# A change to a kernel

A Trainium2 kernel in raw Bass. Each change is traced through the code before it is run; then its result is given, and at the end why.

## The inputs

The reference program's inputs, by name, type and shape:

~~~text
x: float32 [3125, 32]
src: int32 [50000]
dst: int32 [50000]
edge_attr_16: float32 [50000, 16]
edge_attr_4: float32 [50000, 4]
edge_attr_8: float32 [50000, 8]
L0_gnn_W1m: float32 [80, 64]
L0_gnn_b1m: float32 [64]
L0_gnn_W2m: float32 [64, 32]
L0_gnn_b2m: float32 [32]
L0_gnn_W1u: float32 [64, 64]
L0_gnn_b1u: float32 [64]
L0_gnn_W2u: float32 [64, 32]
L0_gnn_b2u: float32 [32]
L1_gnn_fc_w1: float32 [8, 256]
L1_gnn_fc_w2: float32 [256, 256]
~~~

## The kernel

This version passes the check below. Parts that the changes do not touch are left out, as marked.

~~~python
from contextlib import ExitStack
import numpy as np
import concourse.bass as bass
from concourse import mybir
ALU = mybir.AluOpType
ACT = mybir.ActivationFunctionType
AX_X = mybir.AxisListType.X
F32 = mybir.dt.float32
BF16 = mybir.dt.bfloat16
I32 = mybir.dt.int32
P = 128
N, D = 3125, 32
E = 50000
TILES = 4
GE = TILES * P
NG = -(-E // GE)
EP = NG * GE
DEF, DEA, DES = 16, 4, 8
WIN = P - DEF
NO_DST = 1 << 20
OFF_TABLE = 3200
NB = -(-(OFF_TABLE + WIN) // P)
NT = NB * P
HB = NB // 2
DH = 64
HID = 256
MUL = 8
NCH = -(-NT // 512)
SLOTS = 4
LEAD = 2
ROUNDS = (NG - LEAD) // SLOTS
SPLIT = 3
KS = SPLIT * SPLIT * DES
EC = EP // 16
EPS = 1e-5
HSCALE = float(np.sqrt(2.0) / (np.sqrt(DES) * np.sqrt(HID)))
OSCALE = float(1.0 / np.sqrt(E / N))
C_S = float(np.sqrt(1.0 / 128.0)) * HSCALE * OSCALE
C_V = float(np.sqrt(3.0 / 128.0) / np.sqrt(3.0)) * HSCALE * OSCALE
C_S3 = C_S / float(np.sqrt(3.0))
MAX_SWEEPS = -(-N // WIN)
# ... lines 42 to 51 left out
    def count(self, more):
        return self.p * NG + self.i * SLOTS + (self.c + 1 + more)
    def filled(self, each):
        uses = len(range(self.slot, NG, SLOTS))
        return self.p * (uses * each) + self.i * each + (self.c // SLOTS + 1) * each
def sweep(eng, p, step, drain):
    for c in range(LEAD):
        step(Group(p, 0, c))
    with eng.Fori(0, ROUNDS) as i:
        for c in range(LEAD, LEAD + SLOTS):
            step(Group(p, i, c))
    drain(Group(p, 0, NG))
def gnn_program(nc, x_t, x_rows, src_g, dst_row, dst_tiles, ef_t, sh_tiles, es_t,
                W1m, b1m, W2m_t, b2m, W1u, b1u, W2u, b2u, fc_w1, fc_w2, fold_rows, out):
    with ExitStack() as ctx:
        def sb(name, shape, dt=F32):
            return ctx.enter_context(nc.sbuf_tensor(name, shape, dt))
        def sem(name):
            return ctx.enter_context(nc.semaphore(name))
        def sems(name):
            return [sem(f"{name}{s}") for s in range(SLOTS)]
        src_table = nc.dram_tensor("src_table", [NT, DH], F32).ap()
        dst_table = nc.dram_tensor("dst_table", [NT, DH], F32).ap()
        x1_table = nc.dram_tensor("x1_table", [NT, D], F32).ap()
        es_stack = nc.dram_tensor("es_stack", [KS, EP], BF16).ap()
        range_rows = nc.dram_tensor("range_rows", [NG, 2], I32).ap()
        upd_hid = sb("upd_hid", [DH + 1, NT])
        xt1 = upd_hid
        upd_in = sb("upd_in", [P, NT])
        sums1 = sb("sums1", [P, NT])
        tables = sb("tables", [P, 2, NB, DH])
        x_nm = sb("x_nm", [P, NB, D])
        y = sb("y", [P, NB, D])
        yy = sb("yy", [P, NB, D])
        total = sb("total", [P, NB])
        squares = sb("squares", [P, NB])
        eps = sb("eps", [P, 1])
        std = sb("std", [P, NB])
        rstd = sb("rstd", [P, NB])
        x1 = sb("x1", [P, NB, D])
        out_sb = sb("out_sb", [P, NB, D])
        w_tab = sb("w_tab", [D + 1, 2 * DH])
        w_msg_t = sb("w_msg_t", [D, DH + 1])
        w_upd_a = sb("w_upd_a", [D, DH])
        w_upd = sb("w_upd", [P, DH])
        b_upd = sb("b_upd", [DH, 1])
        w_out = sb("w_out", [DH + 1, D])
        w1s = sb("w1s", [KS, HID], BF16)
        w1f = sb("w1f", [DES, HID])
        w1p = [sb(f"w1p{n}", [DES, HID], BF16) for n in range(SPLIT)]
        w2 = sb("w2", [P, 2, HID])
        fold = sb("fold", [P, D])
# ... lines 104 to 124 left out
        es = sb("es", [P, EC])
        esp = [sb(f"esp{n}", [P, EC], BF16) for n in range(SPLIT)]
# ... lines 127 to 143 left out
        pa = sb("pa", [P, TILES, 2 * MUL * MUL])
        pv = sb("pv", [P, TILES, 4, MUL * MUL])
        msg = [sb(f"msg{b}", [P, TILES, 2 * D]) for b in range(2)]
        x1_by_i = sb("x1_by_i", [P, NB, D])
        big = [ctx.enter_context(nc.psum_tensor(f"big{n}", [P, 1024], F32)) for n in range(3)]
        small = [ctx.enter_context(nc.psum_tensor(f"small{n}", [P, 512], F32)) for n in range(2)]
        banks = [b[:, 512 * h:512 * h + 512] for b in big for h in range(2)] + [s[:, :] for s in small]
# ... lines 151 to 153 left out
        x_in, tab_w, upd_w, dst_grouped, dst_by_tile, es_loaded, mlp1_w, sh_loaded = (
            sem(n) for n in ("x_in", "tab_w", "upd_w", "dst_grouped", "dst_by_tile", "es_loaded", "mlp1_w",
                             "sh_loaded"))
        cleared, nodes_in, ef_w, iotas, table_ps, table_act, table_dve = (
            sem(n) for n in ("cleared", "nodes_in", "ef_w", "iotas", "table_ps", "table_act", "table_dve"))
        src_table_out, dst_table_out, ranges_set, ranges_out, range_row_in, range_all_in = (
            sem(n) for n in ("src_table_out", "dst_table_out", "ranges_set", "ranges_out", "range_row_in",
                             "range_all_in"))
        sweeps_set, windows_set, es_cast, es_rest, es_parts_out, w1_parts, w1_stacked = (
            sem(n) for n in ("sweeps_set", "windows_set", "es_cast", "es_rest", "es_parts_out", "w1_parts",
                             "w1_stacked"))
        dve_chain = sem("dve_chain")
        window_base, sh_scaled, hot_away, vec_feats, vec_prods, vec_sums, scaled_feats = (
            sem(n) for n in ("window_base", "sh_scaled", "hot_away", "vec_feats", "vec_prods", "vec_sums",
                             "scaled_feats"))
        shifted = sem("shifted")
        tab_zero, scal_feats, indices_seen = sem("tab_zero"), sem("scal_feats"), sem("indices_seen")
        src_in, dstb_in, pre_in, gathered0, es_landed, gathered1 = (
            sems(n) for n in ("src_in", "dstb_in", "pre_in", "gathered0", "es_landed", "gathered1"))
        src1_in = sems("src1_in")
        hot_ready, pre_mm, pre_sum, relu0, seg0, added0 = (
            sem(n) for n in ("hot_ready", "pre_mm", "pre_sum", "relu0", "seg0", "added0"))
        upd_mm, upd_w_mm, upd_w_set, upd_relu, y_mm, centred, squared, var_set, std_set, x1_set, x1_out = (
            sem(n) for n in ("upd_mm", "upd_w_mm", "upd_w_set", "upd_relu", "y_mm", "centred", "squared", "var_set", "std_set", "x1_set",
                             "x1_out"))
        hid_mm, relu1, w_mm, prods, hot1, msgs, seg1, added1 = (
            sem(n) for n in ("hid_mm", "relu1", "w_mm", "prods", "hot1", "msgs", "seg1", "added1"))
        fold_mm, out_set, out_done = (sem(n) for n in ("fold_mm", "out_set", "out_done"))
        block = ctx.enter_context(nc.Block())
        @block.sync
        def _(sp):
            sp.dma_start(dst_g[:, :], dst_row.rearrange("(g e) -> g e", g=NG)).then_inc(dst_grouped, 16)
            sp.dma_start(xt1[0:D + 1, :], x_t).then_inc(x_in, 16)
            sp.dma_start(dst_l[:, :, :].rearrange("p g t -> p (g t)"), dst_tiles).then_inc(dst_by_tile, 16)
            sp.wait_ge(ranges_set, 2)
            sp.dma_start(range_rows, ranges[:, :]).then_inc(ranges_out, 16)
# ... lines 190 to 197 left out
            def load0(g):
                sp.wait_ge(pre_sum, g.count(0))
                sp.dma_start(src_i[g.slot][:, :], src_g[bass.ds(g.at, 1), :, :].rearrange("a p t -> (a p) t")).then_inc(src_in[g.slot], 16)
                sp.dma_start(dst_b[g.slot][:, :],
                             dst_row[bass.ds(g.at * GE, GE)].partition_broadcast(P)).then_inc(dstb_in[g.slot], 16)
                sp.dma_start(hot_t[g.slot][WIN:P, :], ef_t[:, bass.ds(g.at * GE, GE)]).then_inc(pre_in[g.slot], 16)
                first = sp.value_load(base_at[0:1, bass.ds(g.at, 1)], min_val=0, max_val=OFF_TABLE)
                sp.dma_start(d_win[g.slot][0:WIN, :], dst_table[bass.ds(first, WIN), :]).then_inc(pre_in[g.slot], 16)
            sp.wait_ge(dst_table_out, 16)
            with sp.Fori(0, n_sweeps) as p:
                sp.wait_ge(windows_set, p + 1)
                sweep(sp, p, load0, lambda g: None)
            sp.wait_ge(es_parts_out, 16 * SPLIT * SPLIT)
            def load1(g):
                sp.wait_ge(msgs, g.count(0))
                sp.dma_start(src_i1[g.slot][:, :], src_g[bass.ds(g.at, 1), :, :].rearrange("a p t -> (a p) t")).then_inc(src1_in[g.slot], 16)
                sp.dma_start(es_in[g.slot][:, :], es_stack[:, bass.ds(g.at * GE, GE)]).then_inc(es_landed[g.slot], 16)
# ... lines 215 to 224 left out
        def _(pool):
            pool.iota(iota_i[:, :], [[1, P]], base=0, channel_multiplier=0).then_inc(iotas, 1)
            pool.iota(part_i[:, :], [[0, 1]], base=0, channel_multiplier=1).then_inc(iotas, 1)
            pool.wait_ge(iotas, 2)
            for n, (rows, value) in enumerate(((w_upd[DH:P - D, :], 0.0), (upd_in[0:P - D, :], 0.0), (sums1[:, :], 0.0),
                                               (upd_hid[DH:DH + 1, :], 1.0))):
                pool.memset(rows, value).then_inc(cleared, 1)
                pool.wait_ge(cleared, n + 1)
            pool.wait_ge(sweeps_set, 1)
            n_sweeps = pool.value_load(sweeps[0:1, 0:1], min_val=1, max_val=MAX_SWEEPS)
# ... lines 235 to 257 left out
        def _(pe):
            pe.wait_ge(x_in, 16)
            pe.wait_ge(tab_w, 48)
            pe.wait_ge(tab_zero, 1)
            xt_by_b = xt1[0:D + 1, :].rearrange("k (p b) -> k b p", b=NB)
            for c in range(NCH):
                for b in range(4 * c, min(4 * c + 4, NB)):
                    k = b - 4 * c
                    mm = pe.matmul(banks[c][:, k * P:(k + 1) * P], xt_by_b[:, b, :], w_tab[:, :],
                                   start=True, stop=True)
                mm.then_inc(table_ps, 1)
            pe.wait_ge(upd_w, 16 * 8)
            pe.matmul(banks[7][0:DH + 1, 0:DH], w_msg_t[:, :], w_upd_a[:, :], start=True, stop=True).then_inc(upd_w_mm, 1)
            pe.wait_ge(sweeps_set, 1)
            n_sweeps = pe.value_load(sweeps[0:1, 0:1], min_val=1, max_val=MAX_SWEEPS)
            pe.wait_ge(table_act, NCH // 2)
            pe.wait_ge(table_dve, NCH - NCH // 2)
            pe.wait_ge(upd_w_set, 1)
            pe.wait_ge(ef_w, 16 * SLOTS)
            def pre_products(g):
                pe.wait_ge(pre_in[g.slot], g.filled(32))
                pe.wait_ge(hot_ready, g.count(0))
                pe.wait_ge(pre_sum, g.count(SLOTS - 2))
                for t in range(TILES):
                    mm = pe.matmul(pre_ps[g.slot % 2][:, t * DH:(t + 1) * DH], hot_t[g.slot][:, t * P:(t + 1) * P],
                                   d_win[g.slot][:, :], start=True, stop=True)
                mm.then_inc(pre_mm, 1)
# ... lines 285 to 298 left out
            with pe.Fori(0, n_sweeps) as p:
                sweep(pe, p, step0, drain0)
            pe.wait_ge(added0, n_sweeps * NG + 2)
            pe.wait_ge(nodes_in, 32)
            pe.wait_ge(cleared, 4)
            for c in range(NCH):
                w = min(512, NT - 512 * c)
                pe.matmul(banks[c][0:DH, 0:w], w_upd[:, :], upd_in[:, 512 * c:512 * c + w],
                          start=True, stop=True).then_inc(upd_mm, 1)
            pe.wait_ge(upd_relu, NCH)
            hid_by_b = upd_hid[:, :].rearrange("k (p b) -> k b p", b=NB)
            for h in range(2):
                for b in range(HB):
                    mm = pe.matmul(small[h][:, b * D:(b + 1) * D], hid_by_b[:, h * HB + b, :], w_out[:, :],
                                   start=True, stop=True)
                mm.then_inc(y_mm, 1)
            pe.wait_ge(w1_stacked, 16 * SPLIT * SPLIT)
            pe.wait_ge(mlp1_w, 16 * 4)
            def hidden1(g):
                pe.wait_ge(es_landed[g.slot], g.filled(16))
                pe.wait_ge(relu1, g.count(0))
                for c in range(2):
                    mm = pe.matmul(hid_ps[:, c * GE:(c + 1) * GE], w1s[:, c * P:(c + 1) * P], es_in[g.slot][:, :],
                                   start=True, stop=True)
                mm.then_inc(hid_mm, 1)
# ... lines 324 to 351 left out
            pe.wait_ge(added1, n_sweeps * NG + 2)
            sums_by_b = sums1[:, :].rearrange("k (p b) -> k b p", b=NB)
            for h in range(2):
                for b in range(HB):
                    mm = pe.matmul(banks[h][:, b * D:(b + 1) * D], sums_by_b[:, h * HB + b, :], fold[:, :],
                                   start=True, stop=True)
                mm.then_inc(fold_mm, 1)
        @block.scalar
        def _(act):
            act.dma_start(w_tab[0:D, 0:DH], W1m[0:D, :]).then_inc(tab_w, 16)
            act.dma_start(w_tab[0:D, DH:2 * DH], W1m[D:2 * D, :]).then_inc(tab_w, 16)
            act.dma_start(w_tab[D:D + 1, 0:DH], b1m.rearrange("(a n) -> a n", a=1)).then_inc(tab_w, 16)
            act.dma_start(w_msg_t[:, 0:DH], W2m_t).then_inc(upd_w, 16)
            act.dma_start(w_msg_t[:, DH:DH + 1], b2m.rearrange("(n a) -> n a", a=1)).then_inc(upd_w, 16)
            act.dma_start(w_upd_a[:, :], W1u[D:2 * D, :]).then_inc(upd_w, 16)
            act.dma_start(b_upd[:, :], b1u.rearrange("(n a) -> n a", a=1)).then_inc(upd_w, 16)
            act.dma_start(w_out[0:DH, :], W2u).then_inc(upd_w, 16)
            act.dma_start(w_out[DH:DH + 1, :], b2u.rearrange("(a n) -> a n", a=1)).then_inc(upd_w, 16)
            act.dma_start(w_upd[P - D:P, :], W1u[0:D, :]).then_inc(upd_w, 16)
            for c in range(1, NCH, 2):
                act.wait_ge(table_ps, c + 1)
                nb = min(4, NB - 4 * c)
                act.activation(tables[:, :, 4 * c:4 * c + nb, :],
                               banks[c][:, 0:nb * P].rearrange("p (b h f) -> p h b f", h=2, f=DH),
                               ACT.Copy).then_inc(table_act, 1)
            act.wait_ge(table_act, NCH // 2)
            act.wait_ge(table_dve, NCH - NCH // 2)
            act.dma_start(src_table.rearrange("(p b) f -> p (b f)", b=NB),
                          tables[:, 1, :, :].rearrange("p b f -> p (b f)")).then_inc(src_table_out, 16)
            act.dma_start(dst_table.rearrange("(p b) f -> p (b f)", b=NB),
                          tables[:, 0, :, :].rearrange("p b f -> p (b f)")).then_inc(dst_table_out, 16)
            act.dma_start(es[:, :], es_t).then_inc(es_loaded, 16)
            act.dma_start(sh[:, :, :].rearrange("p t k -> p (t k)"), sh_tiles).then_inc(sh_loaded, 16)
            act.dma_start(upd_in[P - D:P, :], x_t[0:D, :]).then_inc(nodes_in, 16)
            act.dma_start(x_nm[:, :, :].rearrange("p b f -> p (b f)"), x_rows).then_inc(nodes_in, 16)
            act.dma_start(fold[:, :], fold_rows).then_inc(upd_w, 16)
            w2_rows = fc_w2.rearrange("(c p) n -> p c n", c=2)
            act.dma_start(w1f[:, :], fc_w1).then_inc(mlp1_w, 16)
            act.dma_start(w2[:, :, 0:64], w2_rows[:, :, 64:128]).then_inc(mlp1_w, 16)
            act.dma_start(w2[:, :, 64:128], w2_rows[:, :, 0:64]).then_inc(mlp1_w, 16)
            act.dma_start(w2[:, :, 128:256], w2_rows[:, :, 128:256]).then_inc(mlp1_w, 16)
            act.wait_ge(cleared, 4)
            act.wait_ge(upd_w_mm, 1)
            act.activation(w_upd[0:DH + 1, :], banks[7][0:DH + 1, 0:DH], ACT.Copy).then_inc(upd_w_set, 1)
            act.wait_ge(es_loaded, 16)
            for n in range(SPLIT):
                if n:
                    act.wait_ge(es_rest, n)
                act.activation(esp[n][:, :], es[:, :], ACT.Copy).then_inc(es_cast, 1)
            act.wait_ge(es_cast, SPLIT)
            for j in range(SPLIT):
                for i in range(SPLIT):
                    r = (j * SPLIT + i) * DES
                    act.dma_start(es_stack[r:r + DES, :].rearrange("f (c e) -> (f c) e", e=EC),
                                  esp[i][:, :]).then_inc(es_parts_out, 16)
            act.wait_ge(w1_parts, 3)
            for j in range(SPLIT):
                for i in range(SPLIT):
                    r = (j * SPLIT + i) * DES
                    act.dma_start(w1s[r:r + DES, :], w1p[j][:, :]).then_inc(w1_stacked, 16)
            act.wait_ge(sh_loaded, 16)
            act.activation(sh8[:, :, 0:1], sh[:, :, 0:1], ACT.Copy, scale=C_S).then_inc(sh_scaled, 1)
            act.activation(sh8[:, :, 1:DEA], sh[:, :, 1:DEA], ACT.Copy, scale=C_S3).then_inc(sh_scaled, 1)
# ... lines 415 to 421 left out
            with act.Fori(0, n_sweeps) as p:
                sweep(act, p, relu_0, lambda g: None)
            for c in range(NCH):
                w = min(512, NT - 512 * c)
                act.wait_ge(upd_mm, c + 1)
                act.activation(upd_hid[0:DH, 512 * c:512 * c + w], banks[c][0:DH, 0:w], ACT.Relu,
                               bias=b_upd[:, :]).then_inc(upd_relu, 1)
            def norm_parts(turn):
                for h in range(2):
                    half = slice(h * HB, (h + 1) * HB)
                    act.wait_ge(centred, 2 * turn + h + 1)
                    act.activation(y[:, half, :], yy[:, half, :], ACT.Square).then_inc(squared, 1)
                for h in range(2):
                    half = slice(h * HB, (h + 1) * HB)
                    act.wait_ge(var_set, 2 * turn + h + 1)
                    act.activation(std[:, half], squares[:, half], ACT.Sqrt, scale=1.0 / D,
                                   bias=eps[:, :]).then_inc(std_set, 1)
            norm_parts(0)
            act.wait_ge(x1_set, 1)
            act.dma_start(x1_table.rearrange("(p b) f -> p (b f)", b=NB),
                          x1_by_i[:, :, :].rearrange("p b f -> p (b f)")).then_inc(x1_out, 16)
            def relu_1(g):
                act.wait_ge(hid_mm, g.count(0))
                act.wait_ge(w_mm, g.count(0))
                act.activation(hid1[g.slot % 2][:, :, :].rearrange("p c e -> p (c e)"), hid_ps[:, :],
                               ACT.Relu).then_inc(relu1, 1)
# ... lines 448 to 472 left out
        def _(dve):
            done = [0]
            def link(ins):
                done[0] += 1
                ins.then_inc(dve_chain, 1)
                dve.wait_ge(dve_chain, done[0])
# ... lines 479 to 486 left out
            dve.wait_ge(iotas, 2)
            dve.tensor_copy(iota[:, :], iota_i[:, :])
            link(dve.tensor_copy(part[:, :], part_i[:, :]))
            def evacuate(c):
                dve.wait_ge(table_ps, c + 1)
                nb = min(4, NB - 4 * c)
                dve.tensor_copy(tables[:, :, 4 * c:4 * c + nb, :],
                                banks[c][:, 0:nb * P].rearrange("p (b h f) -> p h b f", h=2, f=DH)).then_inc(table_dve, 1)
            for c in range(0, NCH, 2):
                evacuate(c)
            dve.wait_ge(range_row_in, 16)
            link(dve.tensor_tensor(spans[:, :], range_row[:, :, 1], range_row[:, :, 0], ALU.subtract))
            link(dve.tensor_reduce(span[:, :], spans[:, :], AX_X, ALU.max))
            link(dve.tensor_scalar(reached[:, :], iota[0:1, 0:MAX_SWEEPS], float(WIN), span[:, 0:1], ALU.mult, ALU.is_le))
            link(dve.tensor_reduce(windows[:, :], reached[:, :], AX_X, ALU.add))
            dve.tensor_copy(sweeps[:, :], windows[:, :]).then_inc(sweeps_set, 1)
            dve.wait_ge(range_all_in, 16)
            dve.wait_ge(dst_by_tile, 16)
            def set_windows(sweep_no):
                if not isinstance(sweep_no, int):
                    dve.wait_ge(shifted, sweep_no)
                dve.tensor_scalar(base[:, :], range_all[:, :, 0], shift[:, 0:1], None, ALU.add).then_inc(window_base, 1)
                dve.wait_ge(window_base, sweep_no + 1)
                dve.tensor_scalar(node_of[:, :], base[:, :], part[:, 0:1], None, ALU.add)
                dve.tensor_scalar(base_at[:, :], base[0:1, :], float(OFF_TABLE), None, ALU.min)
                first = base[:, :, None].to_broadcast([P, NG, TILES])
                dve.tensor_tensor(rel[:, :, :], dst_l[:, :, :], first, ALU.subtract)
                dve.tensor_tensor(neg_rel[:, :, :], first, dst_l[:, :, :], ALU.subtract).then_inc(windows_set, 1)
                dve.wait_ge(windows_set, sweep_no + 1)
                dve.tensor_scalar(shift[:, :], shift[:, :], float(WIN), None, ALU.add).then_inc(shifted, 1)
            set_windows(0)
            for s, n in ((pre_sum, SLOTS), (added0, 2), (seg0, 2), (relu1, 1), (prods, 2), (msgs, SLOTS),
                         (added1, 2), (w_mm, 2), (seg1, SLOTS), (hot1, 1)):
                dve.sem_inc(s, n)
            link(dve.memset(hid[0][:, :, :], 1.0))
            link(dve.memset(hid[1][:, :, :], 1.0))
            for n in range(SPLIT - 1):
                dve.wait_ge(es_cast, n + 1)
                dve.tensor_tensor(es[:, :], es[:, :], esp[n][:, :], ALU.subtract).then_inc(es_rest, 1)
            dve.wait_ge(mlp1_w, 16 * 4)
            for n in range(SPLIT):
                dve.tensor_copy(w1p[n][:, :], w1f[:, :]).then_inc(w1_parts, 1)
                if n < SPLIT - 1:
                    dve.wait_ge(w1_parts, n + 1)
                    link(dve.tensor_tensor(w1f[:, :], w1f[:, :], w1p[n][:, :], ALU.subtract))
            n_sweeps = dve.value_load(sweeps[0:1, 0:1], min_val=1, max_val=MAX_SWEEPS)
            def one_hots(g):
                dve.wait_ge(dstb_in[g.slot], g.filled(16))
                dve.tensor_scalar(hot_t[g.slot][0:WIN, :], dst_b[g.slot][0:WIN, :], node_of[0:WIN, bass.ds(g.at, 1)], None,
# ... lines 536 to 566 left out
                set_windows(g.p + 1)
            with dve.Fori(0, n_sweeps) as p:
                sweep(dve, p, step0, next0)
            def layernorm(src, src_ready, res, turn, normed):
                halves = [slice(h * HB, (h + 1) * HB) for h in range(2)]
                steps = []
                for h, half in enumerate(halves):
                    dve.wait_ge(src_ready, h + 1)
                    steps.append(dve.tensor_tensor(y[:, half, :], src[h][:, 0:HB * D].rearrange("p (b f) -> p b f", f=D),
                                                   res[:, half, :], ALU.add))
                    link(steps[-1])
                    link(dve.tensor_reduce(total[:, half], y[:, half, :], AX_X, ALU.add))
                    dve.scalar_tensor_tensor(out=yy[:, half, :], in0=total[:, half, None].to_broadcast([P, HB, D]),
                                             scalar=-1.0 / D, in1=y[:, half, :], op0=ALU.mult,
                                             op1=ALU.add).then_inc(centred, 1)
                for h, half in enumerate(halves):
                    dve.wait_ge(squared, 2 * turn + h + 1)
                    dve.tensor_reduce(squares[:, half], y[:, half, :], AX_X, ALU.add).then_inc(var_set, 1)
                for h, half in enumerate(halves):
                    dve.wait_ge(std_set, 2 * turn + h + 1)
                    link(dve.reciprocal(rstd[:, half], std[:, half]))
                    last = normed(half, rstd[:, half])
                return last
            def to_x1_by_i(half, r):
                dve.tensor_tensor(x1_by_i[:, half, 0:MUL], yy[:, half, 0:MUL], r[:, :, None].to_broadcast([P, HB, MUL]),
                                  ALU.mult)
                return dve.tensor_tensor(x1_by_i[:, half, MUL:D].rearrange("p b (i u) -> p b u i", i=3),
                                         yy[:, half, MUL:D].rearrange("p b (u i) -> p b u i", i=3),
                                         r[:, :, None, None].to_broadcast([P, HB, MUL, 3]), ALU.mult)
            layernorm(small, y_mm, x_nm, 0, to_x1_by_i).then_inc(x1_set, 1)
            dve.tensor_tensor(x1[:, :, :], yy[:, :, :], rstd[:, :, None].to_broadcast([P, NB, D]), ALU.mult)
            link(dve.memset(shift[:, :], 0.0))
            set_windows(n_sweeps + 1)
            dve.wait_ge(sh_scaled, 3)
# ... lines 601 to 648 left out
            with dve.Fori(0, n_sweeps) as p:
                sweep(dve, p, step1, drain1)
            def to_out(half, r):
                return dve.tensor_tensor(out_sb[:, half, :], yy[:, half, :], r[:, :, None].to_broadcast([P, HB, D]), ALU.mult)
            layernorm(banks, fold_mm, x1, 1, to_out).then_inc(out_set, 1)
def kernel(x, src, dst, edge_attr_16, edge_attr_4, edge_attr_8, L0_gnn_W1m, L0_gnn_b1m, L0_gnn_W2m, L0_gnn_b2m,
           L0_gnn_W1u, L0_gnn_b1u, L0_gnn_W2u, L0_gnn_b2u, L1_gnn_fc_w1, L1_gnn_fc_w2):
    import concourse.bacc as bacc
    from concourse.bass_utils import run_bass_kernel_spmd
    def padded(a, rows, fill=0):
        a = np.asarray(a)
        full = np.full((rows,) + a.shape[1:], fill, a.dtype)
        full[:a.shape[0]] = a
        return full
    xp = padded(x, NT)
    dp = padded(dst, EP, NO_DST)
    fold = np.zeros((2, 2 * D, D), np.float32)
    for w in range(MUL):
        fold[:, w, w] = 1
        for i in range(3):
            fold[:, [(2 + i) * MUL + w, (5 + i) * MUL + w], MUL + 3 * w + i] = 1
    arrays = {
        "x_t": np.concatenate([xp.T, np.ones((1, NT), xp.dtype)]),
        "x_rows": xp.reshape(P, NB * D),
        "src_g": np.ascontiguousarray(padded(src, EP).reshape(NG, TILES, P).transpose(0, 2, 1)),
        "dst_row": dp,
        "dst_tiles": np.ascontiguousarray(dp.reshape(NG * TILES, P).T),
# ... lines 676 to 678 left out
        "W1m": np.asarray(L0_gnn_W1m), "b1m": np.asarray(L0_gnn_b1m),
        "W2m_t": np.ascontiguousarray(np.asarray(L0_gnn_W2m).T), "b2m": np.asarray(L0_gnn_b2m),
        "W1u": np.asarray(L0_gnn_W1u), "b1u": np.asarray(L0_gnn_b1u),
        "W2u": np.asarray(L0_gnn_W2u), "b2u": np.asarray(L0_gnn_b2u),
        "fc_w1": np.asarray(L1_gnn_fc_w1), "fc_w2": np.asarray(L1_gnn_fc_w2),
        "fold_rows": fold.reshape(P, D),
    }
    nc = bacc.Bacc("TRN2", target_bir_lowering=False, num_devices=1)
    ins = {n: nc.dram_tensor(f"in_{n}", a.shape, mybir.dt.from_np(a.dtype), kind="ExternalInput").ap()
           for n, a in arrays.items()}
    out = nc.dram_tensor("out_x", (N, D), F32, kind="ExternalOutput").ap()
# ... lines 690 to 693 left out
~~~

## The check

Each version is built for the chip and then run in the instruction-level simulator with its race detector on. The run must end, and the outputs must be finite and agree with the reference within bounds. A version can fail by a data race, a semaphore race, a deadlock, NaN or inf, wrong values, a read of memory that it has not written, or a refusal by the build. The simulator fills memory that was never written with NaN and refuses most reads of bytes that still belong to an earlier tile.

## Change 1, to the kernel above

~~~diff
--- before.py
+++ after.py
@@ -25,7 +25,10 @@
 DH = 64
 HID = 256
 MUL = 8
-NCH = -(-NT // 512)
+QUADS = P // D
+QP = P // QUADS
+HALF = HB * QP
+NCH = NT // 2 // HALF
 SLOTS = 4
 LEAD = 2
 ROUNDS = (NG - LEAD) // SLOTS
@@ -75,8 +78,8 @@
         x1_table = nc.dram_tensor("x1_table", [NT, D], F32).ap()
         es_stack = nc.dram_tensor("es_stack", [KS, EP], BF16).ap()
         range_rows = nc.dram_tensor("range_rows", [NG, 2], I32).ap()
-        upd_hid = sb("upd_hid", [DH + 1, NT])
-        xt1 = upd_hid
+        upd_hid = sb("upd_hid", [P, NT // 2])
+        xt1 = sb("xt1", [D + 1, NT])
         upd_in = sb("upd_in", [P, NT])
         sums1 = sb("sums1", [P, NT])
         tables = sb("tables", [P, 2, NB, DH])
@@ -84,6 +87,7 @@
         y = sb("y", [P, NB, D])
         yy = sb("yy", [P, NB, D])
         total = sb("total", [P, NB])
+        x_cen = sb("x_cen", [P, NB, D])
         squares = sb("squares", [P, NB])
         eps = sb("eps", [P, 1])
         std = sb("std", [P, NB])
@@ -94,8 +98,10 @@
         w_msg_t = sb("w_msg_t", [D, DH + 1])
         w_upd_a = sb("w_upd_a", [D, DH])
         w_upd = sb("w_upd", [P, DH])
-        b_upd = sb("b_upd", [DH, 1])
-        w_out = sb("w_out", [DH + 1, D])
+        b_upd = sb("b_upd", [P, 1])
+        w_out = sb("w_out", [P, D])
+        w_mean = sb("w_mean", [P, 1])
+        b_out = sb("b_out", [P, D])
         w1s = sb("w1s", [KS, HID], BF16)
         w1f = sb("w1f", [DES, HID])
         w1p = [sb(f"w1p{n}", [DES, HID], BF16) for n in range(SPLIT)]
@@ -144,7 +150,6 @@
         pa = sb("pa", [P, TILES, 2 * MUL * MUL])
         pv = sb("pv", [P, TILES, 4, MUL * MUL])
         msg = [sb(f"msg{b}", [P, TILES, 2 * D]) for b in range(2)]
-        x1_by_i = sb("x1_by_i", [P, NB, D])
         big = [ctx.enter_context(nc.psum_tensor(f"big{n}", [P, 1024], F32)) for n in range(3)]
         small = [ctx.enter_context(nc.psum_tensor(f"small{n}", [P, 512], F32)) for n in range(2)]
         banks = [b[:, 512 * h:512 * h + 512] for b in big for h in range(2)] + [s[:, :] for s in small]
@@ -154,8 +159,8 @@
         x_in, tab_w, upd_w, dst_grouped, dst_by_tile, es_loaded, mlp1_w, sh_loaded = (
             sem(n) for n in ("x_in", "tab_w", "upd_w", "dst_grouped", "dst_by_tile", "es_loaded", "mlp1_w",
                              "sh_loaded"))
-        cleared, nodes_in, ef_w, iotas, table_ps, table_act, table_dve = (
-            sem(n) for n in ("cleared", "nodes_in", "ef_w", "iotas", "table_ps", "table_act", "table_dve"))
+        cleared, nodes_in, ef_w, iotas, table_ps, table_dve = (
+            sem(n) for n in ("cleared", "nodes_in", "ef_w", "iotas", "table_ps", "table_dve"))
         src_table_out, dst_table_out, ranges_set, ranges_out, range_row_in, range_all_in = (
             sem(n) for n in ("src_table_out", "dst_table_out", "ranges_set", "ranges_out", "range_row_in",
                              "range_all_in"))
@@ -167,7 +172,7 @@
             sem(n) for n in ("window_base", "sh_scaled", "hot_away", "vec_feats", "vec_prods", "vec_sums",
                              "scaled_feats"))
         shifted = sem("shifted")
-        tab_zero, scal_feats, indices_seen = sem("tab_zero"), sem("scal_feats"), sem("indices_seen")
+        tab_zero, scal_feats, indices_seen, w_out_set, w1_in = (sem(n) for n in ("tab_zero", "scal_feats", "indices_seen", "w_out_set", "w1_in"))
         src_in, dstb_in, pre_in, gathered0, es_landed, gathered1 = (
             sems(n) for n in ("src_in", "dstb_in", "pre_in", "gathered0", "es_landed", "gathered1"))
         src1_in = sems("src1_in")
@@ -179,11 +184,12 @@
         hid_mm, relu1, w_mm, prods, hot1, msgs, seg1, added1 = (
             sem(n) for n in ("hid_mm", "relu1", "w_mm", "prods", "hot1", "msgs", "seg1", "added1"))
         fold_mm, out_set, out_done = (sem(n) for n in ("fold_mm", "out_set", "out_done"))
+        table_parts = [(h, f) for t in (1, 0) for h in range(2) for f in (2 * t, 2 * t + 1)]
         block = ctx.enter_context(nc.Block())
         @block.sync
         def _(sp):
+            sp.dma_start(xt1[:, :], x_t).then_inc(x_in, 16)
             sp.dma_start(dst_g[:, :], dst_row.rearrange("(g e) -> g e", g=NG)).then_inc(dst_grouped, 16)
-            sp.dma_start(xt1[0:D + 1, :], x_t).then_inc(x_in, 16)
             sp.dma_start(dst_l[:, :, :].rearrange("p g t -> p (g t)"), dst_tiles).then_inc(dst_by_tile, 16)
             sp.wait_ge(ranges_set, 2)
             sp.dma_start(range_rows, ranges[:, :]).then_inc(ranges_out, 16)
@@ -201,12 +207,21 @@
                 sp.dma_start(dst_b[g.slot][:, :],
                              dst_row[bass.ds(g.at * GE, GE)].partition_broadcast(P)).then_inc(dstb_in[g.slot], 16)
                 sp.dma_start(hot_t[g.slot][WIN:P, :], ef_t[:, bass.ds(g.at * GE, GE)]).then_inc(pre_in[g.slot], 16)
+                if g.c < LEAD:
+                    sp.wait_ge(dst_table_out, 16)
                 first = sp.value_load(base_at[0:1, bass.ds(g.at, 1)], min_val=0, max_val=OFF_TABLE)
                 sp.dma_start(d_win[g.slot][0:WIN, :], dst_table[bass.ds(first, WIN), :]).then_inc(pre_in[g.slot], 16)
-            sp.wait_ge(dst_table_out, 16)
             with sp.Fori(0, n_sweeps) as p:
                 sp.wait_ge(windows_set, p + 1)
                 sweep(sp, p, load0, lambda g: None)
+            sp.wait_ge(es_cast, SPLIT)
+            sp.wait_ge(w1_parts, SPLIT)
+            for j in range(SPLIT):
+                for i in range(SPLIT):
+                    r = (j * SPLIT + i) * DES
+                    sp.dma_start(es_stack[r:r + DES, :].rearrange("f (c e) -> (f c) e", e=EC),
+                                 esp[i][:, :]).then_inc(es_parts_out, 16)
+                    sp.dma_start(w1s[r:r + DES, :], w1p[j][:, :]).then_inc(w1_stacked, 16)
             sp.wait_ge(es_parts_out, 16 * SPLIT * SPLIT)
             def load1(g):
                 sp.wait_ge(msgs, g.count(0))
@@ -226,9 +241,8 @@
             pool.iota(iota_i[:, :], [[1, P]], base=0, channel_multiplier=0).then_inc(iotas, 1)
             pool.iota(part_i[:, :], [[0, 1]], base=0, channel_multiplier=1).then_inc(iotas, 1)
             pool.wait_ge(iotas, 2)
-            for n, (rows, value) in enumerate(((w_upd[DH:P - D, :], 0.0), (upd_in[0:P - D, :], 0.0), (sums1[:, :], 0.0),
-                                               (upd_hid[DH:DH + 1, :], 1.0))):
-                pool.memset(rows, value).then_inc(cleared, 1)
+            for n, rows in enumerate((w_upd[DH:P - D, :], upd_in[0:P - D, :], sums1[:, :])):
+                pool.memset(rows, 0.0).then_inc(cleared, 1)
                 pool.wait_ge(cleared, n + 1)
             pool.wait_ge(sweeps_set, 1)
             n_sweeps = pool.value_load(sweeps[0:1, 0:1], min_val=1, max_val=MAX_SWEEPS)
@@ -259,19 +273,18 @@
             pe.wait_ge(x_in, 16)
             pe.wait_ge(tab_w, 48)
             pe.wait_ge(tab_zero, 1)
-            xt_by_b = xt1[0:D + 1, :].rearrange("k (p b) -> k b p", b=NB)
-            for c in range(NCH):
-                for b in range(4 * c, min(4 * c + 4, NB)):
-                    k = b - 4 * c
-                    mm = pe.matmul(banks[c][:, k * P:(k + 1) * P], xt_by_b[:, b, :], w_tab[:, :],
-                                   start=True, stop=True)
+            xt_by_b = xt1[:, :].rearrange("k (p b) -> k b p", b=NB)
+            for k, (h, f) in enumerate(table_parts):
+                for q in range(QUADS):
+                    mm = pe.matmul(banks[k][q * QP:(q + 1) * QP, 0:HALF], w_tab[:, f * D:(f + 1) * D],
+                                   xt_by_b[:, h * HB:(h + 1) * HB, q * QP:(q + 1) * QP], start=True, stop=True)
                 mm.then_inc(table_ps, 1)
-            pe.wait_ge(upd_w, 16 * 8)
-            pe.matmul(banks[7][0:DH + 1, 0:DH], w_msg_t[:, :], w_upd_a[:, :], start=True, stop=True).then_inc(upd_w_mm, 1)
+            pe.wait_ge(upd_w, 16 * 9)
+            pe.wait_ge(table_dve, 1)
+            pe.matmul(banks[0][0:DH + 1, 0:DH], w_msg_t[:, :], w_upd_a[:, :], start=True, stop=True).then_inc(upd_w_mm, 1)
             pe.wait_ge(sweeps_set, 1)
             n_sweeps = pe.value_load(sweeps[0:1, 0:1], min_val=1, max_val=MAX_SWEEPS)
-            pe.wait_ge(table_act, NCH // 2)
-            pe.wait_ge(table_dve, NCH - NCH // 2)
+            pe.wait_ge(table_dve, len(table_parts))
             pe.wait_ge(upd_w_set, 1)
             pe.wait_ge(ef_w, 16 * SLOTS)
             def pre_products(g):
@@ -299,21 +312,24 @@
             with pe.Fori(0, n_sweeps) as p:
                 sweep(pe, p, step0, drain0)
             pe.wait_ge(added0, n_sweeps * NG + 2)
-            pe.wait_ge(nodes_in, 32)
-            pe.wait_ge(cleared, 4)
+            pe.wait_ge(nodes_in, 48)
+            pe.wait_ge(cleared, 3)
             for c in range(NCH):
-                w = min(512, NT - 512 * c)
-                pe.matmul(banks[c][0:DH, 0:w], w_upd[:, :], upd_in[:, 512 * c:512 * c + w],
-                          start=True, stop=True).then_inc(upd_mm, 1)
+                for k in range(2):
+                    mm = pe.matmul(banks[c][k * DH:(k + 1) * DH, 0:HALF], w_upd[:, :],
+                                   upd_in[:, (k * NCH + c) * HALF:(k * NCH + c + 1) * HALF], start=True, stop=True)
+                mm.then_inc(upd_mm, 1)
+            pe.wait_ge(w_out_set, 1)
             pe.wait_ge(upd_relu, NCH)
-            hid_by_b = upd_hid[:, :].rearrange("k (p b) -> k b p", b=NB)
             for h in range(2):
-                for b in range(HB):
-                    mm = pe.matmul(small[h][:, b * D:(b + 1) * D], hid_by_b[:, h * HB + b, :], w_out[:, :],
-                                   start=True, stop=True)
+                for q in range(QUADS):
+                    rows = slice(q // 2 * DH, (q // 2 + 1) * DH)
+                    hid_by_b = upd_hid[rows, :].rearrange("k (p b) -> k b p", b=NB)
+                    mm = pe.matmul(small[h][q * QP:(q + 1) * QP, 0:HALF], w_out[rows, :],
+                                   hid_by_b[:, h * HB:(h + 1) * HB, q % 2 * QP:(q % 2 + 1) * QP], start=True, stop=True)
                 mm.then_inc(y_mm, 1)
             pe.wait_ge(w1_stacked, 16 * SPLIT * SPLIT)
-            pe.wait_ge(mlp1_w, 16 * 4)
+            pe.wait_ge(mlp1_w, 16 * 3)
             def hidden1(g):
                 pe.wait_ge(es_landed[g.slot], g.filled(16))
                 pe.wait_ge(relu1, g.count(0))
@@ -352,63 +368,47 @@
             pe.wait_ge(added1, n_sweeps * NG + 2)
             sums_by_b = sums1[:, :].rearrange("k (p b) -> k b p", b=NB)
             for h in range(2):
-                for b in range(HB):
-                    mm = pe.matmul(banks[h][:, b * D:(b + 1) * D], sums_by_b[:, h * HB + b, :], fold[:, :],
-                                   start=True, stop=True)
+                for q in range(QUADS):
+                    mm = pe.matmul(banks[h][q * QP:(q + 1) * QP, 0:HALF], fold[:, :],
+                                   sums_by_b[:, h * HB:(h + 1) * HB, q * QP:(q + 1) * QP], start=True, stop=True)
                 mm.then_inc(fold_mm, 1)
         @block.scalar
         def _(act):
+            act.dma_start(w1f[:, :], fc_w1).then_inc(w1_in, 16)
             act.dma_start(w_tab[0:D, 0:DH], W1m[0:D, :]).then_inc(tab_w, 16)
             act.dma_start(w_tab[0:D, DH:2 * DH], W1m[D:2 * D, :]).then_inc(tab_w, 16)
             act.dma_start(w_tab[D:D + 1, 0:DH], b1m.rearrange("(a n) -> a n", a=1)).then_inc(tab_w, 16)
+            act.dma_start(es[:, :], es_t).then_inc(es_loaded, 16)
             act.dma_start(w_msg_t[:, 0:DH], W2m_t).then_inc(upd_w, 16)
             act.dma_start(w_msg_t[:, DH:DH + 1], b2m.rearrange("(n a) -> n a", a=1)).then_inc(upd_w, 16)
             act.dma_start(w_upd_a[:, :], W1u[D:2 * D, :]).then_inc(upd_w, 16)
-            act.dma_start(b_upd[:, :], b1u.rearrange("(n a) -> n a", a=1)).then_inc(upd_w, 16)
-            act.dma_start(w_out[0:DH, :], W2u).then_inc(upd_w, 16)
-            act.dma_start(w_out[DH:DH + 1, :], b2u.rearrange("(a n) -> a n", a=1)).then_inc(upd_w, 16)
+            for k in range(2):
+                act.dma_start(b_upd[k * DH:(k + 1) * DH, :], b1u.rearrange("(n a) -> n a", a=1)).then_inc(upd_w, 16)
+                act.dma_start(w_out[k * DH:(k + 1) * DH, :], W2u).then_inc(upd_w, 16)
+            act.dma_start(b_out[:, :], b2u.partition_broadcast(P)).then_inc(upd_w, 16)
             act.dma_start(w_upd[P - D:P, :], W1u[0:D, :]).then_inc(upd_w, 16)
-            for c in range(1, NCH, 2):
-                act.wait_ge(table_ps, c + 1)
-                nb = min(4, NB - 4 * c)
-                act.activation(tables[:, :, 4 * c:4 * c + nb, :],
-                               banks[c][:, 0:nb * P].rearrange("p (b h f) -> p h b f", h=2, f=DH),
-                               ACT.Copy).then_inc(table_act, 1)
-            act.wait_ge(table_act, NCH // 2)
-            act.wait_ge(table_dve, NCH - NCH // 2)
+            act.wait_ge(es_loaded, 16)
+            act.activation(esp[0][:, :], es[:, :], ACT.Copy).then_inc(es_cast, 1)
+            act.wait_ge(table_dve, 4)
             act.dma_start(src_table.rearrange("(p b) f -> p (b f)", b=NB),
                           tables[:, 1, :, :].rearrange("p b f -> p (b f)")).then_inc(src_table_out, 16)
+            act.wait_ge(table_dve, 8)
             act.dma_start(dst_table.rearrange("(p b) f -> p (b f)", b=NB),
                           tables[:, 0, :, :].rearrange("p b f -> p (b f)")).then_inc(dst_table_out, 16)
-            act.dma_start(es[:, :], es_t).then_inc(es_loaded, 16)
+            for n in range(1, SPLIT):
+                act.wait_ge(es_rest, n)
+                act.activation(esp[n][:, :], es[:, :], ACT.Copy).then_inc(es_cast, 1)
+            act.wait_ge(cleared, 3)
+            act.wait_ge(upd_w_mm, 1)
+            act.activation(w_upd[0:DH + 1, :], banks[0][0:DH + 1, 0:DH], ACT.Copy).then_inc(upd_w_set, 1)
             act.dma_start(sh[:, :, :].rearrange("p t k -> p (t k)"), sh_tiles).then_inc(sh_loaded, 16)
             act.dma_start(upd_in[P - D:P, :], x_t[0:D, :]).then_inc(nodes_in, 16)
             act.dma_start(x_nm[:, :, :].rearrange("p b f -> p (b f)"), x_rows).then_inc(nodes_in, 16)
-            act.dma_start(fold[:, :], fold_rows).then_inc(upd_w, 16)
+            act.dma_start(fold[:, :], fold_rows).then_inc(nodes_in, 16)
             w2_rows = fc_w2.rearrange("(c p) n -> p c n", c=2)
-            act.dma_start(w1f[:, :], fc_w1).then_inc(mlp1_w, 16)
             act.dma_start(w2[:, :, 0:64], w2_rows[:, :, 64:128]).then_inc(mlp1_w, 16)
             act.dma_start(w2[:, :, 64:128], w2_rows[:, :, 0:64]).then_inc(mlp1_w, 16)
             act.dma_start(w2[:, :, 128:256], w2_rows[:, :, 128:256]).then_inc(mlp1_w, 16)
-            act.wait_ge(cleared, 4)
-            act.wait_ge(upd_w_mm, 1)
-            act.activation(w_upd[0:DH + 1, :], banks[7][0:DH + 1, 0:DH], ACT.Copy).then_inc(upd_w_set, 1)
-            act.wait_ge(es_loaded, 16)
-            for n in range(SPLIT):
-                if n:
-                    act.wait_ge(es_rest, n)
-                act.activation(esp[n][:, :], es[:, :], ACT.Copy).then_inc(es_cast, 1)
-            act.wait_ge(es_cast, SPLIT)
-            for j in range(SPLIT):
-                for i in range(SPLIT):
-                    r = (j * SPLIT + i) * DES
-                    act.dma_start(es_stack[r:r + DES, :].rearrange("f (c e) -> (f c) e", e=EC),
-                                  esp[i][:, :]).then_inc(es_parts_out, 16)
-            act.wait_ge(w1_parts, 3)
-            for j in range(SPLIT):
-                for i in range(SPLIT):
-                    r = (j * SPLIT + i) * DES
-                    act.dma_start(w1s[r:r + DES, :], w1p[j][:, :]).then_inc(w1_stacked, 16)
             act.wait_ge(sh_loaded, 16)
             act.activation(sh8[:, :, 0:1], sh[:, :, 0:1], ACT.Copy, scale=C_S).then_inc(sh_scaled, 1)
             act.activation(sh8[:, :, 1:DEA], sh[:, :, 1:DEA], ACT.Copy, scale=C_S3).then_inc(sh_scaled, 1)
@@ -422,9 +422,8 @@
             with act.Fori(0, n_sweeps) as p:
                 sweep(act, p, relu_0, lambda g: None)
             for c in range(NCH):
-                w = min(512, NT - 512 * c)
                 act.wait_ge(upd_mm, c + 1)
-                act.activation(upd_hid[0:DH, 512 * c:512 * c + w], banks[c][0:DH, 0:w], ACT.Relu,
+                act.activation(upd_hid[:, c * HALF:(c + 1) * HALF], banks[c][:, 0:HALF], ACT.Relu,
                                bias=b_upd[:, :]).then_inc(upd_relu, 1)
             def norm_parts(turn):
                 for h in range(2):
@@ -439,7 +438,7 @@
             norm_parts(0)
             act.wait_ge(x1_set, 1)
             act.dma_start(x1_table.rearrange("(p b) f -> p (b f)", b=NB),
-                          x1_by_i[:, :, :].rearrange("p b f -> p (b f)")).then_inc(x1_out, 16)
+                          x1[:, :, :].rearrange("p b f -> p (b f)")).then_inc(x1_out, 16)
             def relu_1(g):
                 act.wait_ge(hid_mm, g.count(0))
                 act.wait_ge(w_mm, g.count(0))
@@ -487,19 +486,19 @@
             dve.wait_ge(iotas, 2)
             dve.tensor_copy(iota[:, :], iota_i[:, :])
             link(dve.tensor_copy(part[:, :], part_i[:, :]))
-            def evacuate(c):
-                dve.wait_ge(table_ps, c + 1)
-                nb = min(4, NB - 4 * c)
-                dve.tensor_copy(tables[:, :, 4 * c:4 * c + nb, :],
-                                banks[c][:, 0:nb * P].rearrange("p (b h f) -> p h b f", h=2, f=DH)).then_inc(table_dve, 1)
-            for c in range(0, NCH, 2):
-                evacuate(c)
             dve.wait_ge(range_row_in, 16)
             link(dve.tensor_tensor(spans[:, :], range_row[:, :, 1], range_row[:, :, 0], ALU.subtract))
             link(dve.tensor_reduce(span[:, :], spans[:, :], AX_X, ALU.max))
             link(dve.tensor_scalar(reached[:, :], iota[0:1, 0:MAX_SWEEPS], float(WIN), span[:, 0:1], ALU.mult, ALU.is_le))
             link(dve.tensor_reduce(windows[:, :], reached[:, :], AX_X, ALU.add))
             dve.tensor_copy(sweeps[:, :], windows[:, :]).then_inc(sweeps_set, 1)
+            def evacuate(k):
+                h, f = table_parts[k]
+                dve.wait_ge(table_ps, k + 1)
+                nc.vector.transpose(tables[:, f // 2, h * HB:(h + 1) * HB, f % 2 * D:(f % 2 + 1) * D],
+                                    banks[k][:, 0:HALF].rearrange("p (b f) -> p b f", f=D)).then_inc(table_dve, 1)
+            for k in range(4):
+                evacuate(k)
             dve.wait_ge(range_all_in, 16)
             dve.wait_ge(dst_by_tile, 16)
             def set_windows(sweep_no):
@@ -515,6 +514,8 @@
                 dve.wait_ge(windows_set, sweep_no + 1)
                 dve.tensor_scalar(shift[:, :], shift[:, :], float(WIN), None, ALU.add).then_inc(shifted, 1)
             set_windows(0)
+            for k in range(4, 8):
+                evacuate(k)
             for s, n in ((pre_sum, SLOTS), (added0, 2), (seg0, 2), (relu1, 1), (prods, 2), (msgs, SLOTS),
                          (added1, 2), (w_mm, 2), (seg1, SLOTS), (hot1, 1)):
                 dve.sem_inc(s, n)
@@ -523,12 +524,16 @@
             for n in range(SPLIT - 1):
                 dve.wait_ge(es_cast, n + 1)
                 dve.tensor_tensor(es[:, :], es[:, :], esp[n][:, :], ALU.subtract).then_inc(es_rest, 1)
-            dve.wait_ge(mlp1_w, 16 * 4)
+            dve.wait_ge(w1_in, 16)
             for n in range(SPLIT):
                 dve.tensor_copy(w1p[n][:, :], w1f[:, :]).then_inc(w1_parts, 1)
                 if n < SPLIT - 1:
                     dve.wait_ge(w1_parts, n + 1)
                     link(dve.tensor_tensor(w1f[:, :], w1f[:, :], w1p[n][:, :], ALU.subtract))
+            dve.wait_ge(upd_w, 16 * 9)
+            link(dve.tensor_reduce(w_mean[:, :], w_out[:, :], AX_X, ALU.add))
+            dve.scalar_tensor_tensor(out=w_out[:, :], in0=w_mean[:, 0:1].to_broadcast([P, D]), scalar=-1.0 / D,
+                                     in1=w_out[:, :], op0=ALU.mult, op1=ALU.add).then_inc(w_out_set, 1)
             n_sweeps = dve.value_load(sweeps[0:1, 0:1], min_val=1, max_val=MAX_SWEEPS)
             def one_hots(g):
                 dve.wait_ge(dstb_in[g.slot], g.filled(16))
@@ -567,18 +572,16 @@
                 set_windows(g.p + 1)
             with dve.Fori(0, n_sweeps) as p:
                 sweep(dve, p, step0, next0)
-            def layernorm(src, src_ready, res, turn, normed):
+            def centre(rows):
+                link(dve.tensor_reduce(total[:, :], rows[:, :, :], AX_X, ALU.add))
+                link(dve.scalar_tensor_tensor(out=x_cen[:, :, :], in0=total[:, :, None].to_broadcast([P, NB, D]),
+                                              scalar=-1.0 / D, in1=rows[:, :, :], op0=ALU.mult, op1=ALU.add))
+            def layernorm(src, src_ready, turn, normed):
                 halves = [slice(h * HB, (h + 1) * HB) for h in range(2)]
-                steps = []
                 for h, half in enumerate(halves):
                     dve.wait_ge(src_ready, h + 1)
-                    steps.append(dve.tensor_tensor(y[:, half, :], src[h][:, 0:HB * D].rearrange("p (b f) -> p b f", f=D),
-                                                   res[:, half, :], ALU.add))
-                    link(steps[-1])
-                    link(dve.tensor_reduce(total[:, half], y[:, half, :], AX_X, ALU.add))
-                    dve.scalar_tensor_tensor(out=yy[:, half, :], in0=total[:, half, None].to_broadcast([P, HB, D]),
-                                             scalar=-1.0 / D, in1=y[:, half, :], op0=ALU.mult,
-                                             op1=ALU.add).then_inc(centred, 1)
+                    link(nc.vector.transpose(y[:, half, :], src[h][:, 0:HALF].rearrange("p (b f) -> p b f", f=D)))
+                    dve.tensor_tensor(yy[:, half, :], y[:, half, :], x_cen[:, half, :], ALU.add).then_inc(centred, 1)
                 for h, half in enumerate(halves):
                     dve.wait_ge(squared, 2 * turn + h + 1)
                     dve.tensor_reduce(squares[:, half], y[:, half, :], AX_X, ALU.add).then_inc(var_set, 1)
@@ -587,14 +590,14 @@
                     link(dve.reciprocal(rstd[:, half], std[:, half]))
                     last = normed(half, rstd[:, half])
                 return last
-            def to_x1_by_i(half, r):
-                dve.tensor_tensor(x1_by_i[:, half, 0:MUL], yy[:, half, 0:MUL], r[:, :, None].to_broadcast([P, HB, MUL]),
-                                  ALU.mult)
-                return dve.tensor_tensor(x1_by_i[:, half, MUL:D].rearrange("p b (i u) -> p b u i", i=3),
-                                         yy[:, half, MUL:D].rearrange("p b (u i) -> p b u i", i=3),
-                                         r[:, :, None, None].to_broadcast([P, HB, MUL, 3]), ALU.mult)
-            layernorm(small, y_mm, x_nm, 0, to_x1_by_i).then_inc(x1_set, 1)
-            dve.tensor_tensor(x1[:, :, :], yy[:, :, :], rstd[:, :, None].to_broadcast([P, NB, D]), ALU.mult)
+            def to_x1(half, r):
+                return dve.tensor_tensor(x1[:, half, :], yy[:, half, :], r[:, :, None].to_broadcast([P, HB, D]), ALU.mult)
+            dve.wait_ge(nodes_in, 48)
+            link(dve.tensor_tensor(x_nm[:, :, :], x_nm[:, :, :], b_out[:, None, :].to_broadcast([P, NB, D]), ALU.add))
+            centre(x_nm)
+            layernorm(small, y_mm, 0, to_x1).then_inc(x1_set, 1)
+            dve.wait_ge(x1_set, 1)
+            centre(x1)
             link(dve.memset(shift[:, :], 0.0))
             set_windows(n_sweeps + 1)
             dve.wait_ge(sh_scaled, 3)
@@ -649,8 +652,12 @@
             with dve.Fori(0, n_sweeps) as p:
                 sweep(dve, p, step1, drain1)
             def to_out(half, r):
-                return dve.tensor_tensor(out_sb[:, half, :], yy[:, half, :], r[:, :, None].to_broadcast([P, HB, D]), ALU.mult)
-            layernorm(banks, fold_mm, x1, 1, to_out).then_inc(out_set, 1)
+                dve.tensor_tensor(out_sb[:, half, 0:MUL], yy[:, half, 0:MUL], r[:, :, None].to_broadcast([P, HB, MUL]),
+                                  ALU.mult)
+                return dve.tensor_tensor(out_sb[:, half, MUL:D].rearrange("p b (u i) -> p b i u", i=3),
+                                         yy[:, half, MUL:D].rearrange("p b (i u) -> p b i u", i=3),
+                                         r[:, :, None, None].to_broadcast([P, HB, 3, MUL]), ALU.mult)
+            layernorm(banks, fold_mm, 1, to_out).then_inc(out_set, 1)
 def kernel(x, src, dst, edge_attr_16, edge_attr_4, edge_attr_8, L0_gnn_W1m, L0_gnn_b1m, L0_gnn_W2m, L0_gnn_b2m,
            L0_gnn_W1u, L0_gnn_b1u, L0_gnn_W2u, L0_gnn_b2u, L1_gnn_fc_w1, L1_gnn_fc_w2):
     import concourse.bacc as bacc
@@ -662,14 +669,16 @@
         return full
     xp = padded(x, NT)
     dp = padded(dst, EP, NO_DST)
+    by_i = np.concatenate([np.arange(MUL), MUL + np.arange(3 * MUL).reshape(MUL, 3).T.ravel()])
     fold = np.zeros((2, 2 * D, D), np.float32)
     for w in range(MUL):
         fold[:, w, w] = 1
         for i in range(3):
-            fold[:, [(2 + i) * MUL + w, (5 + i) * MUL + w], MUL + 3 * w + i] = 1
+            fold[:, [(2 + i) * MUL + w, (5 + i) * MUL + w], (1 + i) * MUL + w] = 1
+    fold[fold.any(2)] -= 1 / D
     arrays = {
         "x_t": np.concatenate([xp.T, np.ones((1, NT), xp.dtype)]),
-        "x_rows": xp.reshape(P, NB * D),
+        "x_rows": np.ascontiguousarray(xp[:, by_i]).reshape(P, NB * D),
         "src_g": np.ascontiguousarray(padded(src, EP).reshape(NG, TILES, P).transpose(0, 2, 1)),
         "dst_row": dp,
         "dst_tiles": np.ascontiguousarray(dp.reshape(NG * TILES, P).T),
@@ -679,7 +688,7 @@
         "W1m": np.asarray(L0_gnn_W1m), "b1m": np.asarray(L0_gnn_b1m),
         "W2m_t": np.ascontiguousarray(np.asarray(L0_gnn_W2m).T), "b2m": np.asarray(L0_gnn_b2m),
         "W1u": np.asarray(L0_gnn_W1u), "b1u": np.asarray(L0_gnn_b1u),
-        "W2u": np.asarray(L0_gnn_W2u), "b2u": np.asarray(L0_gnn_b2u),
+        "W2u": np.ascontiguousarray(np.asarray(L0_gnn_W2u)[:, by_i]), "b2u": np.ascontiguousarray(np.asarray(L0_gnn_b2u)[by_i]),
         "fc_w1": np.asarray(L1_gnn_fc_w1), "fc_w2": np.asarray(L1_gnn_fc_w2),
         "fold_rows": fold.reshape(P, D),
     }
~~~

### Trace

**Step 1. The diff, hunk by hunk.**
- Constants: `QUADS` 4, `QP` 32, `HALF` 13·32 = 416, `NCH` 3328//2//416 = 4 (was 7).
- Buffers: `upd_hid` becomes [128, 1664]; `xt1` gets its own [33, 3328]; `x_cen`, `w_mean`, `b_out` are new; `b_upd` and `w_out` grow to 128 rows; `x1_by_i` goes.
- Semaphores: `table_act` goes; `w_out_set` and `w1_in` come.
- SP: `x_t` loads first, the `dst_table_out` wait moves into `load0`, and the `es_stack`/`w1s` stores move here.
- Pool: three memsets instead of four.
- PE: the table, update, output and fold products produce features on partitions.
- ACT: DMAs and casts are reordered; `upd_hid` is written on 128 partitions.
- DVE: table evacuation by transpose, `w_out` centred, a new `centre`, and a new `layernorm`.
- Host: columns permuted by `by_i`, fold rows centred.

**Step 2. Table indices.** `table_parts` is (0,2),(0,3),(1,2),(1,3),(0,0),(0,1),(1,0),(1,1), in banks 0 to 7. For k=0, q=3, the output is `banks[0][96:128, 0:416]`, the stationary operand is `w_tab[:, 64:96]` (33×32), and the moving operand is 33×13×32 = 416 columns. One bank holds 512. Column b·32+p on partition 96+j is feature j of node (96+p)·26+b. Does the transpose land it properly? Each 32×32 block swaps within its quadrant, giving `tables[96+p, 1, b, j]`. The store `"(p b) f"` wants just that. k=7 gives f=1, h=1, so `tables[:, 0, 13:26, 32:64]`. All columns are covered once.

**Step 3. Legality of these operands.** The Trainium skill's TensorE page ties the column tile to the output's start partition, 0/32/64/96, so 96 with 32 columns fits. Rows start at 0. The DVE transpose reads PSUM and writes SBUF in fp32; the VectorE page gives it as independent 32×32 blocks, and 128 and 416 both divide by 32. The skill does not say how a three-dimensional pattern is treated; the inner dimension of 32 makes each block one b, so stream order agrees. This stays the least supported operand.

**Step 4. Does any bank get rewritten early?** PE runs all eight parts without reuse, then `pe.wait_ge(table_dve, 1)` guards `banks[0]`, whose reader is k=0. DVE meanwhile reads banks 1 onward. ACT reads bank 0 after `upd_w_mm`; the sweep starts after `table_dve` 8 and `upd_w_set` 1.

**Step 5. Counts.** `upd_w`: two `w_msg_t`, `w_upd_a`, two `b_upd`, two `w_out`, `b_out`, `w_upd` = 9, so 144 is attainable. `nodes_in`: `upd_in`, `x_nm`, `fold` = 48. `mlp1_w`: three w2 DMAs = 48. `cleared` ends at 3. `es_cast` and `w1_parts` reach 3; `es_parts_out` and `w1_stacked` reach 144. Printed waits match each; unseen waits on these names cannot be judged.

**Step 6. Start-up cycle?** ACT casts `esp[0]`, then waits `table_dve` 4. DVE reaches that after `sweeps_set`, which needs `range_row_in` from SP, itself fed by DVE's ranges (partly left out). SP needs no table for those. DVE then runs `set_windows(0)` and parts 4 to 7, whose `table_ps` 8 needs no DVE turn beyond `tab_zero`. ACT passes `table_dve` 8, and then the cast chain alternates: DVE waits `es_cast` 1, sets `es_rest` 1; ACT writes `esp[1]`, `es_cast` 2; DVE sets `es_rest` 2; ACT finishes. DVE next needs `w1_in` and `upd_w` 144, both from DMAs issued before ACT blocked. ACT's `upd_w_mm` comes from PE after `table_dve` 1. No cycle appears.

**Step 7. Does the moved `dst_table_out` wait expose a read?** In `load0`, c=0 and c=1 take the wait before reading `dst_table`; c=2..5 follow on the same sequencer. The earlier DMAs in group 0 read only inputs and write slots permitted by `pre_sum`. `base_at` remains behind `windows_set`. `src_table` is stored after `table_dve` 4, when exactly the f=2,3 parts are done; its gather is left out.

**Step 8. Moved stores on SP.** They come after the first pass, but `load1` waits `es_parts_out` 144 and PE waits `w1_stacked` 144. DVE needs neither in pass one. `esp` and `w1p` sources are complete by `es_cast` 3 and `w1_parts` 3.

**Step 9. Update network.** c=3, k=1 reads columns (4+3)·416 = 2912 to 3328 and lands in `banks[3][64:128]`. ACT writes `upd_hid[:, 1248:1664]`. Thus partition half k holds nodes k·1664 onward, p from 64k. For q=3, rows 64:128 and local p 32:64 give p 96:128. Both stationary and moving operands start at partition 64. Could the row tiles collide in `small[h]`? Tiles at rows 0 and 64 write different quadrants; the PSUM page measures the collision per bank and quadrant, although it also quotes AWS forbidding different row tiles in one bank at once. The measured clause favours the code, with some residue for silicon.

**Step 10. Bias and centring.** The lost row of ones is replaced by `x_nm + b_out`. `w_out` is row-centred after `upd_w` 144 with a link between reduce and subtract; PE waits `w_out_set`. So y has zero mean, and `x_cen` is the centred remainder; yy equals the former centred sum. `centre` is linked throughout.

**Step 11. `layernorm` hazards.** The transpose into `y` is linked before the add; ACT squares into `y` only after `centred`. `squared`, `var_set`, `std_set` keep 2·turn+h+1. `x1_set` is raised by the second half and waited for before `centre(x1)`. ACT's DMA only shares reads of `x1`. Turn 1 overwrites `yy` after DVE's waits for `squared` and `x1_set`, which cover its turn-0 reads. For `small`, ACT's `relu_1` begins after `x1_set`, hence after DVE's reads; `hid_ps`' bank is not printed.

**Step 12. Ordering of features.** `by_i` puts old column 8+3w+i at 8+8i+w, applied to `x_rows`, `W2u`, `b2u` and the fold column `(1+i) * MUL + w`. `to_out` undoes it with `(i u)` to `(u i)`. `x1_table` retains the same i-major rows as before. Fold rows 8..15 are zero and `fold.any(2)` skips them; every other row loses 1/32 per column. The input path `x_t` and `W1u` stays unpermuted on both sides.

**Step 13. Space.** `xt1` adds 13312 bytes, `upd_hid` saves 6656, `x_cen` replaces `x1_by_i`, and `w_mean` plus `b_out` add 132. Net growth is 6788 bytes per partition; the total cannot be formed from the printed lines.

**Step 14. Weighing.** No certain fault was found. The riskiest new access is `nc.vector.transpose` from PSUM with 13×32 patterns; its data ordering is closed by `dve.wait_ge(table_ps, k + 1)` and its geometry by the 32-wide inner dimension. Remaining risks are builder rules about that instruction, 33-row operands with 32-column tiles, and space. The forecast is a pass.

Verdict before the run: it passes the check (chance of passing: 75 in 100).

### Result

The version passed the check.

## Why change 1 passed

A near version failed with a data race:

~~~text
PsumBankConflict: PSUM bank conflict (core 0): DVE READ(small1) and the earlier PE WRITE(small1) both use PSUM bank 7, partitions 0-31, and nothing orders them: the earlier instruction is PE instruction #33 and engine DVE is only synchronized with PE instructions through #32.
Prior Instruction I-655 :  PE Matmult wait:S[upd_w]>=144 out=[dt.float32@small1_set+416:[[512, 65], [1, 64]]] in=[dt.float32@w_upd_a_set:[[64, 32], [1, 64]], dt.float32@w_msg_t_set:[[65, 32], [1, 65]]] start_tensor_calc=True stop_tensor_calc=True tile_size=(32, 128) tile_position=(0, 0)  update:S[upd_w_mm]++1
[cut]
~~~

From that version to this one:

~~~diff
--- before.py
+++ after.py
@@ -281,5 +281,6 @@
                 mm.then_inc(table_ps, 1)
             pe.wait_ge(upd_w, 16 * 9)
-            pe.matmul(banks[7][0:DH + 1, HALF:HALF + DH], w_msg_t[:, :], w_upd_a[:, :], start=True, stop=True).then_inc(upd_w_mm, 1)
+            pe.wait_ge(table_dve, 1)
+            pe.matmul(banks[0][0:DH + 1, 0:DH], w_msg_t[:, :], w_upd_a[:, :], start=True, stop=True).then_inc(upd_w_mm, 1)
             pe.wait_ge(sweeps_set, 1)
             n_sweeps = pe.value_load(sweeps[0:1, 0:1], min_val=1, max_val=MAX_SWEEPS)
@@ -400,5 +401,5 @@
             act.wait_ge(cleared, 3)
             act.wait_ge(upd_w_mm, 1)
-            act.activation(w_upd[0:DH + 1, :], banks[7][0:DH + 1, HALF:HALF + DH], ACT.Copy).then_inc(upd_w_set, 1)
+            act.activation(w_upd[0:DH + 1, :], banks[0][0:DH + 1, 0:DH], ACT.Copy).then_inc(upd_w_set, 1)
             act.dma_start(sh[:, :, :].rearrange("p t k -> p (t k)"), sh_tiles).then_inc(sh_loaded, 16)
             act.dma_start(upd_in[P - D:P, :], x_t[0:D, :]).then_inc(nodes_in, 16)
~~~

The easiest break is the small product of `w_msg_t` and `w_upd_a`, which needs a PSUM bank just after the table products. `table_parts` has 8 entries, so the tables now fill all eight banks. The earlier kernel used 7, leaving `banks[7]` free for this product.

The near version kept `banks[7]`, at columns 416 to 479. The message names that write, PE #33, against a DVE read of `small1`, bank 7, partitions 0-31. Eight parts of four matmuls make 32 PE instructions, so being synchronized "through #32" matches `dve.wait_ge(table_ps, k + 1)` at k=7. The reader is likely `evacuate(7)`; the DVE instruction is cut from the message. Disjoint columns do not help: the Trainium skill's PSUM page gives the collision per bank and quadrant, and the message agrees.

This version writes `banks[0]` after `pe.wait_ge(table_dve, 1)`. The first `table_dve` increment is `evacuate(0)`, the reader of bank 0, and DVE's later evacuations read banks 1 to 7. ACT reads bank 0 after `upd_w_mm`, and PE waits `upd_w_set` before the sweeps. The deciding rule, that a bank's reader must be ordered before its next writer, comes from the page and the message; the order comes from the code.

The trace in hindsight. Step 4 decided it: `table_dve` 1 orders the reader of bank 0 before PE's reuse. Step 14 ranks the transpose as riskiest and does not mention this bank. Step 11 settles `small` by ACT's `relu_1`, but `relu_1` only reads `hid_ps`; the PSUM writer is PE's `hidden1`, which does not wait for `x1_set`. Its output spans 2 × 512 = 1024 columns, so `hid_ps` likely lies in a `big` tensor; its definition, and the next writer of `small`, are left out. The pass settles, for the simulator, the transpose's 13×32 pattern, the 33-row operands and the space. The two row tiles in one bank of step 9 stay open on the chip (not run): AWS's wording forbids simultaneous access to one bank, while the measured collision is per quadrant.

To carry over. When a change makes one stage fill every PSUM bank, look for any small product that relied on a spare bank, and check that its write waits for the last reader of the bank it takes, even at disjoint columns.
